# Gated cross-attention block with a top-8 routed expert feed-forward layer

A Trainium2 kernel in raw Bass, and a series of changes to it. Each change is traced through the code, then its result is given.

The kernel runs gated cross-attention over B batches, then a feed-forward layer in which each token goes to its top 8 of E experts, each taking at most C tokens. Queries and keys are split into bf16 planes, transposed on the tensor engine, multiplied once to find row maxima and again, shifted by them, to be exponentiated and multiplied with the values. While one batch is attended, the next is prepared, and the batch before it is normalised, routed and scattered by Pool into `slots`. An expert loop then reads `slots` through a ring of 16 buffers, applies the expert weights, and adds weighted rows into four DRAM accumulators that are summed into `xall` at the end. Each engine has its own program, and semaphore counts order every hand-over; weights of later experts are loaded over attention buffers once those are finished with.

## The inputs

The reference program's inputs, by name, type and shape:

~~~text
x: float32 [4, 256, 256]
ctx_1024: float32 [4, 256, 128]
fside_BxSx2_0: float32 [4, 256, 2]
g_xattn: float32 [1]
g_ffn: float32 [1]
L0_xattn_Wq: float32 [256, 256]
L0_xattn_Wkv: float32 [128, 512]
L0_xattn_Wout: float32 [256, 256]
L0_xattn_bout: float32 [256]
L0_ffn_router_weight: float32 [64, 256]
L0_ffn_gate_up_proj: float32 [64, 256, 192]
L0_ffn_down_proj: float32 [64, 96, 256]
~~~

## The kernel

This version passes the check below. Parts that the changes do not touch are left out, as marked.

~~~python
from contextlib import ExitStack
import concourse.bass as bass
from concourse import mybir
P = 128
F32 = mybir.dt.float32
BF16 = mybir.dt.bfloat16
U32 = mybir.dt.uint32
I32 = mybir.dt.int32
ALU = mybir.AluOpType
ACT = mybir.ActivationFunctionType
AX = mybir.AxisListType
PARTS = 64
PROD = 48
MAXROWS = 50
VCOLS = 32
LAG = 3
DEN = 8
ACCS = 4
RING = 16
CHUNK = 2
TOPK = 8
TWO_PI = 6.283185307179586
PI_F = 3.1415925
MAGIC = 12582912.0
def need(eng, sem, value):
    if isinstance(value, int) and value <= 0:
        return
    eng.wait_ge(sem, value)
def hold(eng, sem, value):
    eng.wait_ge(sem, value)
    eng.nop(nofuse=True)
class Links:
    def __init__(self, eng, sem, base):
        self.eng, self.sem, self.base, self.n = eng, sem, base, 0
    def link(self, ins):
        self.n += 1
        ins.then_inc(self.sem, 1)
        hold(self.eng, self.sem, self.base + self.n)
def two_part(v):
    hi = float(int(v * 256)) / 256
    return hi, v - hi
def flamingo(nc, x, ctx_1024, fside_BxSx2_0, g_xattn, g_ffn, L0_xattn_Wq, L0_xattn_Wkv, L0_xattn_Wout,
             L0_xattn_bout, L0_ffn_router_weight, L0_ffn_gate_up_proj, L0_ffn_down_proj, out):
    B, N, D = x.shape
    CD = ctx_1024.shape[2]
    HD = 8
    H = D // HD
    T = B * N
    NT = T // P
    TB = N // P
    G = H // 4
    E, _, I2 = L0_ffn_gate_up_proj.shape
    I = I2 // 2
    C = P
    DC = D // P
    ROW = D + E + 4
    ID = D + E
    ITEMS = B * G
    SCALE = float(HD) ** -0.5
    NSC = TB * TOPK
    HALF = HD // 4
    LATE = E // 4
    ROUND_IN = 16 * RING // CHUNK
# ... lines 64 to 71 left out
    slots = nc.dram_tensor("slots", [E * C, ROW], F32, kind="Internal").ap()
    acc = [nc.dram_tensor(f"acc{a}", [T + P, D], F32, kind="Internal").ap() for a in range(ACCS)]
    with ExitStack() as ctx:
        arena = (nc.sbuf_base + 63) // 64 * 64
        top = [arena]
        def at(name, shape, dt, offset):
            return nc.alloc_sbuf_tensor_at(name, shape, dt, offset=offset)
        def sb(name, shape, dt):
            n = 4 if dt != BF16 else 2
            for s in shape[1:]:
                n *= s
            here = top[0]
            top[0] = (here + n + 31) // 32 * 32
            return at(name, shape, dt, here)
        def sem(name):
            return ctx.enter_context(nc.semaphore(name))
        def psum(name, shape, dt):
            return ctx.enter_context(nc.psum_tensor(name, shape, dt))
# ... lines 90 to 93 left out
        end_of_weights = top[0]
        top[0] = late
        qsp = sb("qsp", [P, 2 * TB * H * PARTS], BF16)
        ksp = sb("ksp", [P, 2 * TB * H * PARTS], BF16)
        probs = sb("probs", [P, 2, 4 * 2 * N], F32)
        vaug = sb("vaug", [P, TB, H * VCOLS], F32)
        qT = sb("qT", [P, 4, 2 * N], BF16)
        kT = sb("kT", [P, 4, 2, 2 * N], BF16)
        qm = sb("qm", [P, 2, 2 * N], BF16)
        ksb = sb("ksb", [P, TB * D], F32)
        assert top[0] <= end_of_weights, (top[0], end_of_weights)
        top[0] = end_of_weights
        xall = sb("xall", [P, NT, D], F32)
        identf = sb("identf", [P, P], F32)
        identb = sb("identb", [P, P], BF16)
        before = sb("before", [P, P], BF16)
# ... lines 110 to 132 left out
        wrec = sb("wrec", [P, TB], F32)
        exp8 = sb("exp8", [P, TB, 8], F32)
        wsum = sb("wsum", [P, TB], F32)
        place = sb("place", [P, TB, E], F32)
        drop = sb("drop", [P, TB, E], F32)
        best8 = sb("best8", [P, TB, TOPK], F32)
        shared = top[0]
        qsb = sb("qsb", [P, TB * D], F32)
        rt = sb("rt", [P, TB * D], F32)
        vstage = sb("vstage", [P, TB, D], F32)
        rt2 = sb("rt2", [P, TB * D], F32)
        rest = sb("rest", [P, TB * D], F32)
        xn = sb("xn", [P, TB, D], F32)
        ctxc = sb("ctxc", [P, TB, CD], F32)
# ... lines 147 to 220 left out
        wrec_ready = sem("wrec_ready")
        weigh_links, weighed, seen_done = sem("weigh_links"), sem("weighed"), sem("seen_done")
        rows_ready = sem("rows_ready")
        scattered = sem("scattered")
        xe_in = [sem(f"xe_in{i}") for i in range(RING)]
        xeT_full, xeT_ready, gu_full, sg_ready, h_ready = (
            sem("xeT_full"), sem("xeT_ready"), sem("gu_full"), sem("sg_ready"), sem("h_ready"))
        hT_full, hT_ready, y_full, ye_ready = sem("hT_full"), sem("hT_ready"), sem("y_full"), sem("ye_ready")
        fin_in = [sem(f"fin_in{a}") for a in range(ACCS)]
        pool_links = sem("pool_links")
        fin_links, out_ready, out_done = sem("fin_links"), sem("out_ready"), sem("out_done")
        prep = ["ctxT", "xnT", "q", "kv0", "kv1"]
        SLOT = {0: ("ctxT", None, "xnT"), 1: ("q_a", None, "q"), 2: (None, None, "kv0"), 3: ("kv1", "attnT", "wout_a"),
                4: ("wout", None, None), 5: (None, "ynT", "logit"), 6: (None, None, "rank")}
        epi = ["attnT", "wout", "ynT", "logit", "rank"]
        SLOT_LAST = {3: (None, "attnT", "wout_a"), 4: ("wout", None, None), 5: ("ynT", "logit", None), 6: ("rank", None, None)}
        def jobs_of(names, slot):
            return [name for g in range(G) for name in slot.get(g, ()) if name in names]
        FIRST, MIDDLE, LAST, TAIL = jobs_of(prep, SLOT), jobs_of(prep + epi, SLOT), jobs_of(epi, SLOT_LAST), epi
        BASE1 = len(prep) + len(FIRST)
        BASE_LAST = BASE1 + (B - 2) * len(MIDDLE)
        BASE_TAIL = BASE_LAST + len(LAST)
        def use(region, b, name):
            if region == "pro":
                return ["ctxT", "kv0", "kv1", "xnT", "q"].index(name)
            if region == "first":
                return len(prep) + FIRST.index(name)
            if region == "middle":
                return BASE1 + (b - 1) * len(MIDDLE) + MIDDLE.index(name)
            if region == "last":
                return BASE_LAST + LAST.index(name)
            return BASE_TAIL + TAIL.index(name)
        def jobs_at(region, g):
            if region in ("last", "tail"):
                return SLOT_LAST.get(g, (None,) * 3) if region == "last" else (None,) * 3
            has = prep if region == "first" else prep + epi
            return [n if n and n.removesuffix("_a") in has else None for n in SLOT.get(g, (None,) * 3)]
# ... lines 258 to 263 left out
        def regions(eng, body):
            body("first", 0)
            with eng.Fori(1, B - 1) as b:
                body("middle", b)
            body("last", B - 1)
        def qm_by_act(region, g):
            return g >= 4 and region != "tail"
        def turn(eng, b, what, one, other, links, n):
            buf, done = (qsb, q_rot) if what == "q" else (ksb, k_rot)
            v = buf[:].rearrange("p (t h d) -> p t h d", t=TB, d=HD)
            pairs = buf[:].rearrange("p (t h f a) -> p t h f a", t=TB, h=H, a=2)
            crossed = other.rearrange("p (t h f a) -> p t h f a", t=TB, h=H, a=2)
            c = cosT[:, bass.ds(b * TB, TB), :].unsqueeze(2).to_broadcast([P, TB, H, HD])
            eng.tensor_tensor(one.rearrange("p (t h d) -> p t h d", t=TB, d=HD), v, c, ALU.mult)
            for o in range(2):
                s = sinT[:, bass.ds(b * TB, TB), o::2].unsqueeze(2).to_broadcast([P, TB, H, HD // 2])
                last = eng.tensor_tensor(crossed[:, :, :, :, o], pairs[:, :, :, :, 1 - o], s, ALU.mult)
            last.then_inc(links, 1)
            hold(eng, links, n)
            eng.tensor_tensor(buf[:], one, other, ALU.add).then_inc(done, 1)
        block = ctx.enter_context(nc.Block())
        @block.sync
        def _(sp):
            sp.dma_start(xall[:, 0:TB, :], xf[:, 0:TB, :]).then_inc(x_in, 16)
            sp.dma_start(ctxall[:, 0:TB, :], ctxf[:, 0:TB, :]).then_inc(ctx_in, 16)
            sp.dma_start(pos[:], posf).then_inc(pos_in, 16)
            sp.dma_start(wkv[:], L0_xattn_Wkv).then_inc(wkv_in, 16)
            sp.dma_start(wq[:], L0_xattn_Wq.rearrange("(p c) n -> p (c n)", c=DC)).then_inc(wq_in, 16)
            sp.dma_start(xall[:, TB:NT, :], xf[:, TB:NT, :]).then_inc(x_rest_in, 16)
            sp.dma_start(ctxall[:, TB:NT, :], ctxf[:, TB:NT, :]).then_inc(ctx_rest_in, 16)
            sp.dma_start(rw[:], L0_ffn_router_weight).then_inc(small_in, 16)
            sp.dma_start(gates[:, 0:1], g_xattn.partition_broadcast(P)).then_inc(small_in, 16)
            sp.dma_start(gates[:, 1:2], g_ffn.partition_broadcast(P)).then_inc(small_in, 16)
            sp.dma_start(boutg[:], L0_xattn_bout.partition_broadcast(P)).then_inc(small_in, 16)
            sp.dma_start(wout[:], L0_xattn_Wout.rearrange("(p c) n -> p (c n)", c=DC)).then_inc(wout_in, 16)
# ... lines 299 to 304 left out
            for a in range(ACCS):
                sp.dma_start(acc[a].rearrange("(t p) d -> p t d", p=P),
                             zrow[:, 0:D].unsqueeze(1).to_broadcast([P, NT + 1, D])).then_inc(acc_filled, 16)
            def load_gu(i):
                sp.dma_start(wgu[:, 8 * i:8 * i + 8, :], wgu_src[:, 8 * i:8 * i + 8, :]).then_inc(wgu_in[i], 16)
# ... lines 310 to 314 left out
            sp.wait_ge(slots_filled, 16)
            sp.wait_ge(acc_filled, 16 * ACCS)
            load_gu(early // 8)
            sp.wait_ge(pv_done, ITEMS)
            sp.wait_ge(qm_ready, ITEMS)
            def load_piece(e):
                sp.dma_start(wgu[:, e:e + CHUNK, :], wgu_src[:, e:e + CHUNK, :]).then_inc(wgu_late, 16)
            sp.wait_ge(scattered, 16 * NSC * (B - 1))
            for e in range(RING, 2 * RING, CHUNK):
                load_piece(e)
            sp.wait_ge(wgu_late, ROUND_IN)
            for e in range(2 * RING, 3 * RING, CHUNK):
                load_piece(e)
            sp.wait_ge(scattered, 16 * NSC * B)
            def load_slots(e, r):
                sp.dma_start(xe[:, r, :], slots[bass.ds(e * C, C), :]).then_inc(xe_in[r], 16)
            for r in range(RING):
                load_slots(r, r)
            def reload(it, r):
                sp.wait_ge(acc_done[r % ACCS], 16 * ((RING // ACCS) * (it - 1) + r // ACCS + 1))
                load_slots(it * RING + r, r)
            sp.wait_ge(wgu_late, 2 * ROUND_IN)
            for r in range(RING):
                if r % CHUNK == 0:
                    load_piece(3 * RING + r)
                reload(1, r)
            with sp.Fori(2, E // RING) as it:
                for r in range(RING):
                    reload(it, r)
            for a in range(ACCS):
                sp.wait_ge(acc_done[a], 16 * (E // ACCS))
                for h in range(2):
                    sp.dma_start(fin[a][:, h * 4:h * 4 + 4, :],
                                 acc[a].rearrange("(t p) d -> p t d", p=P)[:, h * 4:h * 4 + 4, :]).then_inc(fin_in[a], 16)
            for h in range(2):
                sp.wait_ge(out_ready, h + 1)
                sp.dma_start(of[:, h * 4:h * 4 + 4, :], xall[:, h * 4:h * 4 + 4, :]).then_inc(out_done, 16)
            sp.wait_ge(out_done, 32)
        @block.tensor
        def _(pe):
            pe.wait_ge(consts, 1)
            def bank_x(region, b, name):
                need(pe, psx_free, use(region, b, name))
            def do(region, b, name):
                name, _, half = name.partition("_")
# ... lines 360 to 408 left out
            def t1(b, g, par):
# ... lines 410 to 412 left out
                for src, o in ((qsp, 0), (ksp, 2 * N)):
                    for ct in range(2):
                        for t in range(TB):
                            col = par * (TB * H * PARTS) + t * H * PARTS + (4 * g + 2 * ct) * PARTS
                            last = pe.transpose(psT1[:, o + ct * N + t * P:o + ct * N + (t + 1) * P],
                                                src[:, bass.ds(col, P)], identb[:])
                last.then_inc(t1_full, 1)
            def logits(b, g, j):
                t, ct = j % 2, j // 2
                need(pe, max_done, b * H + 4 * g + j - 1)
                pe.matmul(psS[t][:], qT[:, g % 4, ct * N + t * P:ct * N + (t + 1) * P], kT[:, g % 4, ct, :],
                          start=True, stop=True).then_inc(s_full, 1)
            def t2(b, g, par):
                hold(pe, m_ready, b * G + g + 1)
                for ct in range(2):
                    for t in range(TB):
                        col = par * (TB * H * PARTS) + t * H * PARTS + (4 * g + 2 * ct) * PARTS
                        last = pe.transpose(psT2[:, ct * N + t * P:ct * N + (t + 1) * P],
                                            qsp[:, bass.ds(col, P)], identb[:])
                last.then_inc(t2_full, 1)
            def shifted(b, g, j):
                h, ct = j % 2, j // 2
                if j == 0:
                    pe.wait_ge(qm_ready, b * G + g + 1)
                need(pe, exp_done, b * H + 4 * g + j - 1)
                for kc in range(TB):
                    last = pe.matmul(psST[h][:, kc * N:(kc + 1) * N],
                                     kT[:, g % 4, ct, h * N + kc * P:h * N + (kc + 1) * P],
                                     qm[:, g % 2, ct * N:(ct + 1) * N], start=True, stop=True)
                last.then_inc(st_full, 1)
            def pv(b, g):
                pe.wait_ge(exp_done, b * H + 4 * g + 4)
                need(pe, normed, b * G + g)
                if g == 0:
                    pe.wait_ge(v_ready, b + 1)
                for kc in range(TB):
                    for j in range(4):
                        last = pe.matmul(psO[32 * j:32 * j + 32, 0:N],
                                         vaug[:, kc, (4 * g + j) * VCOLS:(4 * g + j + 1) * VCOLS],
                                         probs[:, g % 2, (2 * j + kc) * N:(2 * j + kc + 1) * N],
                                         start=(kc == 0), stop=(kc == TB - 1))
                last.then_inc(pv_done, 1)
            def ot(b, g):
                pe.wait_ge(ot_ready, b * G + g + 1)
                for t in range(TB):
                    last = pe.transpose(ps_ot[:, t * P:(t + 1) * P], otsb[:, g % 2, t * P:(t + 1) * P], identf[:])
                last.then_inc(ot_turned, 1)
            def step(region, b, g):
                one, two, three = (item(region, b, g, back) for back in range(1, LAG + 1))
                new = region != "tail"
                jobs = jobs_at(region, g)
                if new:
                    pe.wait_ge(qk_ready, b * G + g + 1)
                    logits(b, g, 0)
                    logits(b, g, 1)
                if one:
                    if two:
                        pe.wait_ge(qm_ready, two[0] * G + two[1] + 1)
                    t2(*one, one[0] % 2)
                if new and g < G - 1:
                    t1(b, g + 1, b % 2)
                if jobs[0]:
                    do(region, b, jobs[0])
                if new:
                    logits(b, g, 2)
                if two:
                    shifted(*two, 0)
                if new:
                    logits(b, g, 3)
                if two:
                    shifted(*two, 1)
                if new and g == G - 1 and region != "last":
                    t1(b + 1, 0, (b + 1) % 2)
                if jobs[1]:
                    do(region, b, jobs[1])
                if three:
                    pv(*three)
                if two:
                    shifted(*two, 2)
                    shifted(*two, 3)
                if three:
                    ot(*three)
                if jobs[2]:
                    do(region, b, jobs[2])
# ... lines 497 to 508 left out
            pe.wait_ge(wout_in, 16)
            pe.wait_ge(pads, 2)
            t1(0, 0, 0)
            def batch(region, b):
                for g in range(G):
                    step(region, b, g)
# ... lines 515 to 520 left out
            for s in (*wd_in, *wgu_in):
                pe.wait_ge(s, 16)
            def to_cols(e, par, r, rounds):
                pe.wait_ge(xe_in[r], 16 * rounds)
                need(pe, xeT_ready, e - 1)
                for c in range(DC):
                    last = pe.transpose(bank_xT[par][:, c * C:(c + 1) * C], xe[:, r, c:D:DC], identf[:])
                last.then_inc(xeT_full, 1)
# ... lines 529 to 535 left out
            def turn_h(e, par):
                pe.wait_ge(h_ready, e + 1)
                need(pe, hT_ready, e - 1)
                pe.transpose(bank_hT[par][0:I, 0:C], hsb[:, par, :], identf[:]).then_inc(hT_full, 1)
            def down(e, par):
                pe.wait_ge(hT_ready, e + 1)
                need(pe, ye_ready, e - 1)
                pe.matmul(bank_y[par][:, 0:D], hT[0:I, par, :], wd[0:I, e, :], start=True, stop=True).then_inc(y_full, 1)
            def estep(s, k, it=0):
                first, final = isinstance(s, int) and s < 1, isinstance(s, int) and s > E - 3
                if not final:
                    e = s + 2
                    to_cols(e, k % 2, (k + 2) % RING, it + (k + 2) // RING + 1)
                if not (isinstance(s, int) and (s + 1 < 0 or s + 1 >= E)):
                    gate_up(s + 1, (k + 1) % 2)
                if not (isinstance(s, int) and (s < 0 or s >= E)):
                    turn_h(s, k % 2)
                if not first:
                    down(s - 1, (k + 1) % 2)
            LOOPS = (E - 5) // RING
            for s in range(-2, 3):
                estep(s, s)
            with pe.Fori(0, LOOPS) as it:
                pe.wait_ge(wgu_late, ROUND_IN * (it + 1))
                for k in range(3, RING + 3):
                    estep(it * RING + k, k, it)
            for s in range(LOOPS * RING + 3, E + 1):
                estep(s, s)
        @block.scalar
        def _(act):
            def take_ctx(b):
                act.copy(ctxc[:], ctxall[:, bass.ds(b * TB, TB), :]).then_inc(ctxc_ready, 1)
            def do(region, b, name):
                if name in (None, "q_a", "wout_a", "wout", "logit", "rank"):
                    return
                act.wait_ge(psx_full, use(region, b, name) + 1)
                if name in ("xnT", "ynT"):
                    act.copy(xT[:].rearrange("p c n -> p (c n)"), psX[:]).then_inc(psx_free, 1)
                elif name == "ctxT":
                    act.copy(ctxT[:], psX[:, 0:N]).then_inc(psx_free, 1)
                elif name == "q":
                    need(act, q_rot, b + 1)
                    act.copy(qsb[:], psX[:]).then_inc(psx_free, 1)
                elif name in ("kv0", "kv1"):
                    t = int(name[2])
                    need(act, v_ready, b + 1)
                    act.copy(vstage[:, t, :], psX[:, D:2 * D]).then_inc(v_staged, 1)
                    need(act, k_rot, b + 1)
                    act.copy(ksb[:, t * D:(t + 1) * D], psX[:, 0:D]).then_inc(psx_free, 1)
                elif name == "attnT":
                    act.copy(attnT[:].rearrange("p c n -> p (c n)"), psX[:]).then_inc(psx_free, 1)
            def evac_qk(n, slot):
                act.wait_ge(t1_full, n + 1)
                act.copy(qT[:, slot, :], psT1[:, 0:2 * N])
                for h in range(2):
                    last = act.copy(kT[64 * h:64 * h + 64, slot, :, h * N:(h + 1) * N],
                                    psT1[64 * h:64 * h + 64, 2 * N:4 * N].rearrange("p (c n) -> p c n", c=2))
                last.then_inc(qk_ready, 1)
            def expo(b, g, j):
                act.wait_ge(st_full, b * H + 4 * g + j + 1)
                if j == 0:
                    need(act, pv_done, b * G + g - 1)
                act.activation(probs[:, g % 2, j * 2 * N:(j + 1) * 2 * N], psST[j % 2][:], ACT.Exp,
                               scale=SCALE).then_inc(exp_done, 1)
            def evac_qm(b, g):
                act.wait_ge(t2_full, b * G + g + 1)
                act.copy(qm[:, g % 2, :], psT2[:, 0:2 * N]).then_inc(qm_ready, 1)
            def evac_ot(b, g):
                act.wait_ge(pv_done, b * G + g + 1)
                act.copy(otsb[:, g % 2, :], psO[:, 0:N]).then_inc(ot_ready, 1)
            def copy_v(b):
                act.wait_ge(v_staged, TB * (b + 1))
                act.copy(vaug[:].rearrange("p t (h c) -> p (t h) c", c=VCOLS)[:, :, 0:HD],
                         vstage[:].rearrange("p t (h d) -> p (t h) d", d=HD)).then_inc(v_ready, 1)
            def weights_of(b):
                act.wait_ge(nbest_ready, b)
                need(act, weighed, b - 1)
                for t in range(TB):
                    act.activation(exp8[:, t, :], best[:, t, :], ACT.Exp, bias=nbest[:, t:t + 1],
                                   accum_out=wsum[:, t:t + 1])
                    last = act.activation(expl[:, t, :], logit[:, t, :], ACT.Exp, bias=nbest[:, t:t + 1])
                last.then_inc(expl_ready, 1)
            def step(region, b, g):
                one, two, three = (item(region, b, g, back) for back in range(1, LAG + 1))
                new = region != "tail"
                jobs = jobs_at(region, g)
                if g == 0 and region in ("first", "middle"):
                    take_ctx(b + 1)
                if (g == 7 and region == "middle") or (g == 6 and region == "last"):
                    weights_of(b)
                if new and g < G - 1:
                    evac_qk(b * G + g + 1, (g + 1) % 4)
                do(region, b, jobs[0])
                if one and qm_by_act(region, g):
                    evac_qm(*one)
                if two:
                    expo(*two, 0)
                    expo(*two, 1)
                do(region, b, jobs[1])
                if three:
                    evac_ot(*three)
                if new and g == G - 1 and region != "last":
                    evac_qk(b * G + G, 0)
                if new and g == 2:
                    copy_v(b)
                if two:
                    expo(*two, 2)
                    expo(*two, 3)
                do(region, b, jobs[2])
# ... lines 645 to 657 left out
            act.wait_ge(small_in, 64)
            act.activation(gates[:, 2:4], gates[:, 0:2], ACT.Tanh).then_inc(gates_ready, 1)
            act.wait_ge(ctx_rest_in, 16)
            evac_qk(0, 0)
            def batch(region, b):
                for g in range(G):
                    step(region, b, g)
# ... lines 665 to 670 left out
            def silu(e, par):
                act.wait_ge(gu_full, e + 1)
                need(act, h_ready, e - 1)
                act.activation(sg[:, par, :], bank_gu[par][:, 0:I], ACT.Silu).then_inc(sg_ready, 1)
            def weigh(e, r, rounds):
                act.wait_ge(y_full, e + 1)
                need(act, acc_done[r % ACCS], 16 * ((RING // ACCS) * rounds + r // ACCS))
                act.activation(ye[:, r % ACCS, :], bank_y[r % 2][:, 0:D], ACT.Copy,
                               scale=xe[:, r, bass.ds(D + e, 1)]).then_inc(ye_ready, 1)
            silu(0, 0)
            silu(1, 1)
            for r in range(RING):
                silu(r + 2, r % 2)
# ... lines 684 to 694 left out
        def _(dve):
            LS = Links(dve, stat_links, 0)
# ... lines 697 to 705 left out
            LT = Links(dve, table_links, 0)
# ... lines 707 to 720 left out
            LT.link(dve.tensor_scalar(cosr[:], cosr[:], PI_F, -PI_F, ALU.min, ALU.max))
            dve.tensor_scalar(red[:], red[:], PI_F, -PI_F, ALU.min, ALU.max).then_inc(tables, 1)
            def normalise(b, t):
                dve.tensor_scalar(xn[:, t, :], xall[:, bass.ds(b * TB + t, 1), :].rearrange("p a d -> p (a d)"),
                                  mv1[:, bass.ds(b * TB + t, 1), 0], rstd1[:, bass.ds(b * TB + t, 1)],
                                  ALU.subtract, ALU.mult).then_inc(xn_ready, 1)
            SPLIT_LINKS = 6
            def split(b, what, part):
# ... lines 729 to 734 left out
                def spread(ap, k):
                    return ap.unsqueeze(2).to_broadcast([P, n, k, HD])
                if part == 0:
                    dve.wait_ge(q_rot if what == "q" else k_rot, b + 1)
                    if what == "q":
                        dve.tensor_copy(to[:, :, PROD // HD, 0:2], zeros[:].unsqueeze(1).to_broadcast([P, n, 2]))
# ... lines 741 to 753 left out
                else:
                    dve.tensor_tensor(to[:, :, 5 if what == "q" else 2, :], r, to[:, :, 3, :],
                                      ALU.subtract).then_inc(split_done, 1)
            def row_max(b, g, j):
                dve.wait_ge(s_full, b * H + 4 * g + j + 1)
                if j == 0:
                    need(dve, m_ready, b * G + g - 1)
                t, ct = j % 2, j // 2
                dve.tensor_reduce(nmax[:, g % 2, t, 2 * ct:2 * ct + 2], psS[t][:].rearrange("p (h k) -> p h k", h=2), AX.X, ALU.max,
                                  negate=True).then_inc(max_done, 1)
            def store_max(b, g, part):
                size = TB * H * PARTS
                to = qsp[:, bass.ds((b % 2) * size, size)].rearrange("p (t h r) -> p t h r", t=TB, r=PARTS)
                to = to[:, :, 4 * g:4 * g + 4, :]
                if part == 0:
                    dve.wait_ge(max_done, b * H + 4 * g + 4)
                    dve.tensor_copy(to[:, :, :, PROD], nmax[:, g % 2]).then_inc(mhi_done, 1)
                else:
                    dve.wait_ge(mhi_done, b * G + g + 1)
                    dve.tensor_tensor(to[:, :, :, PROD + 1], nmax[:, g % 2], to[:, :, :, PROD],
                                      ALU.subtract).then_inc(m_ready, 1)
            def norm(b, g):
# ... lines 776 to 779 left out
                dve.tensor_tensor(attn[:, :, g * 32:(g + 1) * 32].rearrange("p t (j d) -> p t j d", d=HD),
                                  o[:, :, :, 0:HD], rden[:].unsqueeze(3).to_broadcast([P, TB, 4, HD]),
                                  ALU.mult).then_inc(normed, 1)
            def evac_qm(b, g):
                dve.wait_ge(t2_full, b * G + g + 1)
                dve.tensor_copy(qm[:, g % 2, :], psT2[:, 0:2 * N]).then_inc(qm_ready, 1)
            LN_LINKS, ROUTE_LINKS = 2, 6
            def residual(region, b, part):
                n = use(region, b, "wout")
                mine = xall[:, bass.ds((b - 1) * TB, TB), :]
                if part == 0:
                    dve.wait_ge(biased, b)
                    dve.wait_ge(psx_full, n + 1)
                    dve.scalar_tensor_tensor(mine, psX[:].rearrange("p (t d) -> p t d", t=TB), gates[:, 2:3], mine,
                                             ALU.mult, ALU.add).then_inc(psx_free, 1)
                elif part == 1:
                    hold(dve, psx_free, n + 1)
# ... lines 797 to 805 left out
                else:
                    dve.wait_ge(ln_links, (b - 1) * LN_LINKS + 2)
                    dve.tensor_scalar(mv2[:, :, 1], mv2[:, :, 1], 1e-5, None, ALU.add).then_inc(stats2, 1)
            def second_norm(b, t):
                dve.wait_ge(rstd2_ready, b)
                need(dve, scattered, 16 * NSC * (b - 1))
                dve.tensor_scalar(rows[:, t, 0:D], xall[:, bass.ds((b - 1) * TB + t, 1), :].rearrange("p a d -> p (a d)"),
                                  mv2[:, t, 0:1], rstd2[:, t:t + 1], ALU.subtract, ALU.mult).then_inc(y_ready, 1)
            def choose(region, b, part):
                n = use(region, b, "logit")
# ... lines 816 to 824 left out
                elif part == 2:
                    dve.wait_ge(route_links, links + 1)
                    dve.tensor_scalar(nbest[:], best[:, :, 0], -1.0, None, ALU.mult).then_inc(nbest_ready, 1)
                    for t in range(TB):
                        last = dve.match_replace(cut[:, t, :], best[:, t, :], logit[:, t, :], -3.0e38)
# ... lines 830 to 838 left out
            def place_choice(region, b, part):
# ... lines 840 to 842 left out
                if part == 0:
                    dve.wait_ge(psx_full, n + 1)
                    dve.tensor_scalar(drop[:], rank, float(C), 2.0 * E * C, ALU.is_ge, ALU.mult)
                    dve.tensor_tensor(place[:], rank, slot0[:].rearrange("p (t e) -> p t e", t=TB),
                                      ALU.add).then_inc(route_links, 1)
                elif part == 1:
                    dve.wait_ge(route_links, links + 1)
                    dve.tensor_tensor(place[:], place[:], drop[:], ALU.max).then_inc(psx_free, 1)
                elif part == 2:
                    dve.wait_ge(psx_free, n + 1)
                    dve.scalar_tensor_tensor(place[:], place[:], 1.0, chosen[:], ALU.add, ALU.mult).then_inc(route_links, 1)
                elif part == 3:
                    hold(dve, route_links, links + 2)
# ... lines 856 to 861 left out
            def factor(b):
                need(dve, weighed, b - 1)
                dve.wait_ge(expl_ready, b)
                dve.reciprocal(wrec[:], wsum[:]).then_inc(wrec_ready, 1)
            BESIDE = {0: (["n0"], [], ["n1"], [], []),
                      3: ([], [], [], ["q0"], ["q1"]),
# ... lines 868 to 871 left out
            BESIDE_LAST = {4: (["r0"], ["r1"], ["r2"], ["r3"], ["y0", "y1"]),
# ... lines 873 to 893 left out
            def step(region, b, g):
                one, three = item(region, b, g, 1), item(region, b, g, LAG)
                new = region != "tail"
                if new:
                    row_max(b, g, 0)
                beside(region, b, g, 0)
                if new:
                    row_max(b, g, 1)
                if one and not qm_by_act(region, g):
                    evac_qm(*one)
                beside(region, b, g, 1)
                if new:
                    row_max(b, g, 2)
                beside(region, b, g, 2)
                if new:
                    row_max(b, g, 3)
                if new:
                    store_max(b, g, 0)
                beside(region, b, g, 3)
                if new:
                    store_max(b, g, 1)
                if g == LAG and region in ("middle", "last"):
                    dve.wait_ge(psx_full, use(region, b, "attnT") + 1)
                if three:
                    norm(*three)
                beside(region, b, g, 4)
# ... lines 920 to 926 left out
            turn(dve, 0, "q", rest[:], probs[:, 0, 0:TB * D], turn_links, 1)
            dve.wait_ge(pads, 2)
            for what in ("q", "k"):
                for part in range(4):
# ... lines 931 to 934 left out
            def batch(region, b):
                for g in range(G):
                    step(region, b, g)
# ... lines 938 to 949 left out
            def evac_xT(e, par):
                dve.wait_ge(xeT_full, e + 1)
                need(dve, gu_full, e - 1)
                dve.tensor_copy(xeT[:, par, :], bank_xT[par][:, 0:DC * C]).then_inc(xeT_ready, 1)
            def times_up(e, par):
                dve.wait_ge(sg_ready, e + 1)
                need(dve, hT_full, e - 1)
                dve.tensor_tensor(hsb[:, par, :], bank_gu[par][:, I:I2], sg[:, par, :], ALU.mult).then_inc(h_ready, 1)
            def evac_hT(e, par):
                dve.wait_ge(hT_full, e + 1)
                need(dve, y_full, e - 1)
                dve.tensor_copy(hT[0:I, par, :], bank_hT[par][0:I, 0:C]).then_inc(hT_ready, 1)
            def estep(s, k):
                known = isinstance(s, int)
                if not (known and s + 2 >= E):
                    evac_xT(s + 2, k % 2)
                if not (known and (s + 1 < 0 or s + 1 >= E)):
                    times_up(s + 1, (k + 1) % 2)
                if not (known and (s < 0 or s >= E)):
                    evac_hT(s, k % 2)
            for s in range(-2, 3):
                estep(s, s)
            LOOPS = (E - 5) // RING
            with dve.Fori(0, LOOPS) as it:
                for k in range(3, RING + 3):
                    estep(it * RING + k, k)
            for s in range(LOOPS * RING + 3, E + 1):
                estep(s, s)
            L = Links(dve, fin_links, 0)
            for a in range(ACCS):
                dve.wait_ge(fin_in[a], 32)
                for h in range(2):
                    mine = xall[:, 4 * h:4 * h + 4, :]
                    last = dve.scalar_tensor_tensor(mine, fin[a][:, 4 * h:4 * h + 4, :], gates[:, 3:4], mine,
                                                    ALU.mult, ALU.add)
                    if a == ACCS - 1:
                        last.then_inc(out_ready, 1)
                if a < ACCS - 1:
                    L.link(last)
        @block.gpsimd
        def _(pool):
            LP = Links(pool, pool_links, 0)
            LP.link(pool.memset(zrow[:], 0.0))
            pool.iota(zrow[:, ID:ID + 1].bitcast(I32), [[0, 1]], base=T, channel_multiplier=1).then_inc(zrow_ready, 1)
            pool.memset(before[:], 0.0)
# ... lines 995 to 1003 left out
            def root1(tiles, n):
                pool.wait_ge(stats1, n)
                LP.link(pool.tensor_scalar(rstd1[:, tiles], mv1[:, tiles, 1], 1e-5, None, ALU.add))
                pool.tensor_tensor(rstd1[:, tiles], rstd1[:, tiles], half_neg[:, tiles], ALU.pow).then_inc(rstd1_ready, 1)
            root1(slice(0, TB), 1)
            pool.memset(k16[:, :, MAXROWS:PARTS].bitcast(F32), 0.0)
            pool.memset(k16[:, :, PROD:MAXROWS], 1.0)
            pool.memset(kT[:].bitcast(F32), 0.0).then_inc(pads, 1)
            pool.wait_ge(sin_done, 1)
            pool.wait_ge(psx_free, use("pro", -1, "kv1") + 1)
            turn(pool, 0, "k", rt[:], rt2[:], rope_links, 1)
            LP.link(pool.memset(vaug[:], 0.0))
            pool.memset(vaug[:].rearrange("p t (h c) -> p (t h) c", c=VCOLS)[:, :, DEN:DEN + 1], 1.0).then_inc(pads, 1)
            root1(slice(TB, NT), 2)
            pool.affine_select(out=before[:], in_=before[:], compare_op=ALU.is_ge, fill=1.0, base=0,
                               pattern=[[-1, P]], channel_multiplier=1)
# ... lines 1020 to 1034 left out
            def root(b):
                pool.wait_ge(stats2, b)
                pool.tensor_tensor(rstd2[:], mv2[:, :, 1], half_neg[:, 0:TB], ALU.pow).then_inc(rstd2_ready, 1)
            def scatter(region, b):
                need(pool, scattered, 16 * NSC * (b - 1))
                hold(pool, rows_ready, b)
                pool.tensor_copy(rows[:, :, ID].bitcast(I32), ids[:, bass.ds((b - 1) * TB, TB)]).then_inc(rows_ready, 1)
                pool.wait_ge(chosen_ready, b)
                pool.wait_ge(expl_ready, b)
                pool.tensor_tensor(wbuf[:], expl[:], chosen[:], ALU.mult).then_inc(weigh_links, 1)
                pool.wait_ge(wrec_ready, b)
                hold(pool, weigh_links, b)
                pool.tensor_tensor(rows[:, :, D:ID], wbuf[:], wrec[:].unsqueeze(2).to_broadcast([P, TB, E]),
                                   ALU.mult).then_inc(weighed, 1)
                hold(pool, psx_full, use(region, b, "rank") + 1)
                pool.tensor_tensor(seen[:], seen[:], chosenb[:, 0, :], ALU.add).then_inc(seen_done, 1)
                hold(pool, seen_done, 2 * b - 1)
                pool.tensor_tensor(seen[:], seen[:], chosenb[:, 1, :], ALU.add).then_inc(seen_done, 1)
                pool.wait_ge(weighed, b)
                pool.wait_ge(rows_ready, b + 1)
                hold(pool, idx_ready, b)
                for t in range(TB):
                    for k in range(TOPK):
                        pool.indirect_dma_start(out=slots, out_offset=bass.IndirectOffsetOnAxis(ap=idx[:, t, k:k + 1], axis=0),
                                                in_=rows[:, t, :], in_offset=None, bounds_check=E * C - 1,
                                                oob_is_err=False).then_inc(scattered, 16)
            def bias(b):
                hold(pool, xn_ready, TB * (b + 1))
                mine = xall[:, bass.ds(b * TB, TB), :]
                pool.tensor_tensor(mine, mine, boutg[:].unsqueeze(1).to_broadcast([P, TB, D]), ALU.add).then_inc(biased, 1)
            pool.wait_ge(gates_ready, 1)
            LP.link(pool.tensor_scalar(boutg[:], boutg[:], gates[:, 2:3], None, ALU.mult))
            bias(0)
            def batch(region, b):
# ... lines 1069 to 1072 left out
                if region != "first":
                    root(b)
                    scatter(region, b)
                else:
                    pool.wait_ge(slots_filled, 16)
            regions(pool, batch)
            root(B)
            scatter("tail", B)
            def add_rows(e, r, rounds):
                pool.wait_ge(ye_ready, e + 1)
                hold(pool, acc_done[r % ACCS], 16 * ((RING // ACCS) * rounds + r // ACCS))
                pool.indirect_dma_start(out=acc[r % ACCS],
                                        out_offset=bass.IndirectOffsetOnAxis(ap=xe[:, r, ID:ID + 1].bitcast(U32), axis=0),
                                        in_=ye[:, r % ACCS, :], in_offset=None, bounds_check=T + P - 1, oob_is_err=True,
                                        compute_op=ALU.add).then_inc(acc_done[r % ACCS], 16)
            pool.wait_ge(acc_filled, 16 * ACCS)
            with pool.Fori(0, E // RING) as it:
                for r in range(RING):
                    add_rows(it * RING + r, r, it)
_INS = ["x", "ctx_1024", "fside_BxSx2_0", "g_xattn", "g_ffn", "L0_xattn_Wq", "L0_xattn_Wkv", "L0_xattn_Wout",
        "L0_xattn_bout", "L0_ffn_router_weight", "L0_ffn_gate_up_proj", "L0_ffn_down_proj"]
def kernel(**inputs):
    import numpy as _np
    import concourse.bacc as _bacc
    from concourse import mybir as _mybir
    from concourse.bass_utils import run_bass_kernel_spmd as _run
    nc = _bacc.Bacc("TRN2", target_bir_lowering=False, num_devices=1)
    arrays, args = {}, []
    for name in _INS:
        a = _np.ascontiguousarray(inputs[name])
        arrays[f"in_{name}"] = a
        args.append(nc.dram_tensor(f"in_{name}", a.shape, _mybir.dt.from_np(a.dtype), kind="ExternalInput").ap())
    shape = inputs["x"].shape
    out = nc.dram_tensor("out_0", shape, _mybir.dt.float32, kind="ExternalOutput").ap()
    flamingo(nc, *args, out)
    r = _run(nc, [arrays], core_ids=[0])
    return r.results[0]["out_0"]
~~~

## The check

Each version is built for the chip and then run in the instruction-level simulator with its race detector on. The run must end, and the outputs must be finite and agree with the reference within bounds. A version can fail by a data race (a PSUM bank conflict among them), a semaphore race, a deadlock, NaN or inf, wrong values, a read of memory that it has not written, or a refusal by the build. The simulator fills memory that was never written with NaN and refuses most reads of bytes that still belong to an earlier tile.

## Change 1, to the kernel above

~~~diff
--- before.py
+++ after.py
@@ -97,9 +97,9 @@
         ksp = sb("ksp", [P, 2 * TB * H * PARTS], BF16)
         probs = sb("probs", [P, 2, 4 * 2 * N], F32)
         vaug = sb("vaug", [P, TB, H * VCOLS], F32)
-        qT = sb("qT", [P, 4, 2 * N], BF16)
-        kT = sb("kT", [P, 4, 2, 2 * N], BF16)
+        qk = sb("qk", [P, 4, 4 * N], BF16)
         qm = sb("qm", [P, 2, 2 * N], BF16)
+        qsb = sb("qsb", [P, TB * D], F32)
         ksb = sb("ksb", [P, TB * D], F32)
         assert top[0] <= end_of_weights, (top[0], end_of_weights)
         top[0] = end_of_weights
@@ -137,7 +137,6 @@
         drop = sb("drop", [P, TB, E], F32)
         best8 = sb("best8", [P, TB, TOPK], F32)
         shared = top[0]
-        qsb = sb("qsb", [P, TB * D], F32)
         rt = sb("rt", [P, TB * D], F32)
         vstage = sb("vstage", [P, TB, D], F32)
         rt2 = sb("rt2", [P, TB * D], F32)
@@ -418,10 +417,13 @@
                                                 src[:, bass.ds(col, P)], identb[:])
                 last.then_inc(t1_full, 1)
             def logits(b, g, j):
-                t, ct = j % 2, j // 2
+                a, ct = 64 * (j % 2), j // 2
                 need(pe, max_done, b * H + 4 * g + j - 1)
-                pe.matmul(psS[t][:], qT[:, g % 4, ct * N + t * P:ct * N + (t + 1) * P], kT[:, g % 4, ct, :],
-                          start=True, stop=True).then_inc(s_full, 1)
+                for t in range(TB):
+                    last = pe.matmul(psS[j % 2][:, t * N:(t + 1) * N],
+                                     qk[a:a + PARTS, g % 4, ct * N + t * P:ct * N + (t + 1) * P],
+                                     qk[a:a + PARTS, g % 4, 2 * N + ct * N:2 * N + (ct + 1) * N], start=True, stop=True)
+                last.then_inc(s_full, 1)
             def t2(b, g, par):
                 hold(pe, m_ready, b * G + g + 1)
                 for ct in range(2):
@@ -431,14 +433,14 @@
                                             qsp[:, bass.ds(col, P)], identb[:])
                 last.then_inc(t2_full, 1)
             def shifted(b, g, j):
-                h, ct = j % 2, j // 2
+                a, ct = 64 * (j % 2), j // 2
                 if j == 0:
                     pe.wait_ge(qm_ready, b * G + g + 1)
                 need(pe, exp_done, b * H + 4 * g + j - 1)
                 for kc in range(TB):
-                    last = pe.matmul(psST[h][:, kc * N:(kc + 1) * N],
-                                     kT[:, g % 4, ct, h * N + kc * P:h * N + (kc + 1) * P],
-                                     qm[:, g % 2, ct * N:(ct + 1) * N], start=True, stop=True)
+                    last = pe.matmul(psST[j % 2][:, kc * N:(kc + 1) * N],
+                                     qk[a:a + PARTS, g % 4, 2 * N + ct * N + kc * P:2 * N + ct * N + (kc + 1) * P],
+                                     qm[a:a + PARTS, g % 2, ct * N:(ct + 1) * N], start=True, stop=True)
                 last.then_inc(st_full, 1)
             def pv(b, g):
                 pe.wait_ge(exp_done, b * H + 4 * g + 4)
@@ -586,11 +588,7 @@
                     act.copy(attnT[:].rearrange("p c n -> p (c n)"), psX[:]).then_inc(psx_free, 1)
             def evac_qk(n, slot):
                 act.wait_ge(t1_full, n + 1)
-                act.copy(qT[:, slot, :], psT1[:, 0:2 * N])
-                for h in range(2):
-                    last = act.copy(kT[64 * h:64 * h + 64, slot, :, h * N:(h + 1) * N],
-                                    psT1[64 * h:64 * h + 64, 2 * N:4 * N].rearrange("p (c n) -> p c n", c=2))
-                last.then_inc(qk_ready, 1)
+                act.copy(qk[:, slot, :], psT1[:]).then_inc(qk_ready, 1)
             def expo(b, g, j):
                 act.wait_ge(st_full, b * H + 4 * g + j + 1)
                 if j == 0:
@@ -758,8 +756,7 @@
                 dve.wait_ge(s_full, b * H + 4 * g + j + 1)
                 if j == 0:
                     need(dve, m_ready, b * G + g - 1)
-                t, ct = j % 2, j // 2
-                dve.tensor_reduce(nmax[:, g % 2, t, 2 * ct:2 * ct + 2], psS[t][:].rearrange("p (h k) -> p h k", h=2), AX.X, ALU.max,
+                dve.tensor_reduce(nmax[:, g % 2, :, j], psS[j % 2][:].rearrange("p (t k) -> p t k", t=TB), AX.X, ALU.max,
                                   negate=True).then_inc(max_done, 1)
             def store_max(b, g, part):
                 size = TB * H * PARTS
@@ -1007,8 +1004,7 @@
                 pool.tensor_tensor(rstd1[:, tiles], rstd1[:, tiles], half_neg[:, tiles], ALU.pow).then_inc(rstd1_ready, 1)
             root1(slice(0, TB), 1)
             pool.memset(k16[:, :, MAXROWS:PARTS].bitcast(F32), 0.0)
-            pool.memset(k16[:, :, PROD:MAXROWS], 1.0)
-            pool.memset(kT[:].bitcast(F32), 0.0).then_inc(pads, 1)
+            pool.memset(k16[:, :, PROD:MAXROWS], 1.0).then_inc(pads, 1)
             pool.wait_ge(sin_done, 1)
             pool.wait_ge(psx_free, use("pro", -1, "kv1") + 1)
             turn(pool, 0, "k", rt[:], rt2[:], rope_links, 1)
~~~

The change replaces `qT` and the half-zeroed `kT` with one buffer `qk`, contracts each head over 64 partitions, and moves `qsb` into the space that later holds weights. Two things are to be checked: whether each head's rows in `qk`, scores in `psS` and column in `nmax` belong together, and whether every access to `qsb` ends before weights are loaded over its bytes.

Each transpose in `t1` takes 128 columns from `(4 * g + 2 * ct) * PARTS`, which is two heads of 64. Head `4 * g + 2 * ct` lands on partitions 0–63 of `psT1` and the next on 64–127, queries below column 2N and keys above. `act.copy(qk[:, slot, :], psT1[:])` keeps that layout. In `logits`, `a, ct = 64 * (j % 2), j // 2` selects head `4 * g + j` in both operands. Its two matmuls fill separate halves of `psS[j % 2]`, and `s_full` rises on the second; the Trainium skill's PSUM page states that matmuls complete in program order. `row_max` writes `nmax[:, g % 2, :, j]`, the tile-by-head order that `store_max` copies. `shifted` uses the same `a`, so all three belong together.

`SLOT_LAST` has no `q`, so `qsb` is last filled for batch B - 1, during batch B - 2. `turn` ends in `q_rot`, `split` waits for it and writes `qsp`, and from there `t1_full`, `qk_ready`, `st_full` and `exp_done` lead to `pv_done`. `sp.wait_ge(pv_done, ITEMS)` precedes every `load_piece`, so the weights arrive after the last access.

Verdict: it passes the check.

Result: the version passed the check.

## Change 2, to the kernel above

~~~diff
--- before.py
+++ after.py
@@ -16,6 +16,7 @@
 LAG = 3
 DEN = 8
 ACCS = 4
+FINAL = 8
 RING = 16
 CHUNK = 2
 TOPK = 8
@@ -281,6 +282,10 @@
             last.then_inc(links, 1)
             hold(eng, links, n)
             eng.tensor_tensor(buf[:], one, other, ALU.add).then_inc(done, 1)
+        def acc_of(e):
+            return e % ACCS if e < E - FINAL else ACCS - 2 + e % 2
+        def additions(a, e):
+            return sum(acc_of(x) == a for x in range(e))
         block = ctx.enter_context(nc.Block())
         @block.sync
         def _(sp):
@@ -342,7 +347,7 @@
                 for r in range(RING):
                     reload(it, r)
             for a in range(ACCS):
-                sp.wait_ge(acc_done[a], 16 * (E // ACCS))
+                sp.wait_ge(acc_done[a], 16 * additions(a, E))
                 for h in range(2):
                     sp.dma_start(fin[a][:, h * 4:h * 4 + 4, :],
                                  acc[a].rearrange("(t p) d -> p t d", p=P)[:, h * 4:h * 4 + 4, :]).then_inc(fin_in[a], 16)
@@ -674,7 +679,10 @@
                 act.activation(sg[:, par, :], bank_gu[par][:, 0:I], ACT.Silu).then_inc(sg_ready, 1)
             def weigh(e, r, rounds):
                 act.wait_ge(y_full, e + 1)
-                need(act, acc_done[r % ACCS], 16 * ((RING // ACCS) * rounds + r // ACCS))
+                if isinstance(e, int) and e >= ACCS:
+                    act.wait_ge(acc_done[acc_of(e - ACCS)], 16 * additions(acc_of(e - ACCS), e - ACCS + 1))
+                else:
+                    need(act, acc_done[r % ACCS], 16 * ((RING // ACCS) * rounds + r // ACCS))
                 act.activation(ye[:, r % ACCS, :], bank_y[r % 2][:, 0:D], ACT.Copy,
                                scale=xe[:, r, bass.ds(D + e, 1)]).then_inc(ye_ready, 1)
             silu(0, 0)
@@ -1079,16 +1087,20 @@
             root(B)
             scatter("tail", B)
             def add_rows(e, r, rounds):
+                a = acc_of(e) if isinstance(e, int) else r % ACCS
                 pool.wait_ge(ye_ready, e + 1)
-                hold(pool, acc_done[r % ACCS], 16 * ((RING // ACCS) * rounds + r // ACCS))
-                pool.indirect_dma_start(out=acc[r % ACCS],
+                hold(pool, acc_done[a], 16 * (additions(a, e) if isinstance(e, int) else
+                                              (RING // ACCS) * rounds + r // ACCS))
+                pool.indirect_dma_start(out=acc[a],
                                         out_offset=bass.IndirectOffsetOnAxis(ap=xe[:, r, ID:ID + 1].bitcast(U32), axis=0),
                                         in_=ye[:, r % ACCS, :], in_offset=None, bounds_check=T + P - 1, oob_is_err=True,
-                                        compute_op=ALU.add).then_inc(acc_done[r % ACCS], 16)
+                                        compute_op=ALU.add).then_inc(acc_done[a], 16)
             pool.wait_ge(acc_filled, 16 * ACCS)
-            with pool.Fori(0, E // RING) as it:
+            with pool.Fori(0, E // RING - 1) as it:
                 for r in range(RING):
                     add_rows(it * RING + r, r, it)
+            for r in range(RING):
+                add_rows(E - RING + r, r, E // RING - 1)
 _INS = ["x", "ctx_1024", "fside_BxSx2_0", "g_xattn", "g_ffn", "L0_xattn_Wq", "L0_xattn_Wkv", "L0_xattn_Wout",
         "L0_xattn_bout", "L0_ffn_router_weight", "L0_ffn_gate_up_proj", "L0_ffn_down_proj"]
 def kernel(**inputs):
~~~

The change sends the last eight experts' additions to the last two accumulators only, and unrolls the final round of `add_rows`. Two things are to be checked: whether every wait on `acc_done` in `weigh` names the accumulator and count of the addition that last read that `ye` slot, and whether `add_rows` starts each addition only after the previous one into the same accumulator has landed.

With E = 64, `acc_of` gives `e % 4` below 56, then 2 and 3 alternately. The `ye` slot of expert `e` was last read by the addition of `e - 4`. For an integer `e` from 4 on, `weigh` asks for the additions into that expert's accumulator through `e - 4`: at 60, accumulator 2 at 16 * 15; at 63, accumulator 3 at 16 * 16. A loop's `e` keeps `(RING // ACCS) * rounds + r // ACCS`, exact while `e - 4` is below 56. `silu` is issued two experts ahead, and experts 64 and 65 do not exist, so the last round is no loop trip and its `e` are integers. Every wait names the right addition.

In `add_rows` the loop covers experts 0–47, where `r % ACCS` and the old count are exact. For 48–63, `additions(a, e)` counts every earlier addition into `a`: 14 before expert 56, 17 before 63. One addition per accumulator is in flight, so each count stands for definite experts. The totals are 14, 14, 18 and 18, the 224, 224, 288 and 288 that `sp` awaits, while `reload` reaches only expert 47.

Verdict: it passes the check.

Result: the version passed the check.

## Change 3, on top of change 2

~~~diff
--- before.py
+++ after.py
@@ -16,7 +16,7 @@
 LAG = 3
 DEN = 8
 ACCS = 4
-FINAL = 8
+FINAL = 7
 RING = 16
 CHUNK = 2
 TOPK = 8
@@ -283,9 +283,10 @@
             hold(eng, links, n)
             eng.tensor_tensor(buf[:], one, other, ALU.add).then_inc(done, 1)
         def acc_of(e):
-            return e % ACCS if e < E - FINAL else ACCS - 2 + e % 2
+            return e % ACCS if e < E - FINAL else 1 + (e - E + FINAL) % (ACCS - 1)
         def additions(a, e):
             return sum(acc_of(x) == a for x in range(e))
+        by_end = sorted(range(ACCS), key=lambda a: max(e for e in range(E) if acc_of(e) == a))
         block = ctx.enter_context(nc.Block())
         @block.sync
         def _(sp):
@@ -346,15 +347,15 @@
             with sp.Fori(2, E // RING) as it:
                 for r in range(RING):
                     reload(it, r)
-            for a in range(ACCS):
+            for n, a in enumerate(by_end):
                 sp.wait_ge(acc_done[a], 16 * additions(a, E))
-                for h in range(2):
-                    sp.dma_start(fin[a][:, h * 4:h * 4 + 4, :],
-                                 acc[a].rearrange("(t p) d -> p t d", p=P)[:, h * 4:h * 4 + 4, :]).then_inc(fin_in[a], 16)
-            for h in range(2):
-                sp.wait_ge(out_ready, h + 1)
-                sp.dma_start(of[:, h * 4:h * 4 + 4, :], xall[:, h * 4:h * 4 + 4, :]).then_inc(out_done, 16)
-            sp.wait_ge(out_done, 32)
+                for b in range(B):
+                    sp.dma_start(fin[a][:, b * TB:(b + 1) * TB, :],
+                                 acc[a].rearrange("(t p) d -> p t d", p=P)[:, b * TB:(b + 1) * TB, :]).then_inc(fin_in[a], 16)
+            for b in range(B):
+                sp.wait_ge(out_ready, b + 1)
+                sp.dma_start(of[:, b * TB:(b + 1) * TB, :], xall[:, b * TB:(b + 1) * TB, :]).then_inc(out_done, 16)
+            sp.wait_ge(out_done, 16 * B)
         @block.tensor
         def _(pe):
             pe.wait_ge(consts, 1)
@@ -983,17 +984,15 @@
                     estep(it * RING + k, k)
             for s in range(LOOPS * RING + 3, E + 1):
                 estep(s, s)
-            L = Links(dve, fin_links, 0)
-            for a in range(ACCS):
-                dve.wait_ge(fin_in[a], 32)
-                for h in range(2):
-                    mine = xall[:, 4 * h:4 * h + 4, :]
-                    last = dve.scalar_tensor_tensor(mine, fin[a][:, 4 * h:4 * h + 4, :], gates[:, 3:4], mine,
-                                                    ALU.mult, ALU.add)
-                    if a == ACCS - 1:
-                        last.then_inc(out_ready, 1)
-                if a < ACCS - 1:
-                    L.link(last)
+            for n, a in enumerate(by_end):
+                last_one = n == ACCS - 1
+                for some in (slice(b * TB, (b + 1) * TB) for b in range(B)) if last_one else (slice(0, NT),):
+                    dve.wait_ge(fin_in[a], 16 * (some.stop // TB))
+                    if n:
+                        dve.wait_ge(fin_links, n)
+                    mine = xall[:, some, :]
+                    dve.scalar_tensor_tensor(mine, fin[a][:, some, :], gates[:, 3:4], mine, ALU.mult,
+                                             ALU.add).then_inc(out_ready if last_one else fin_links, 1)
         @block.gpsimd
         def _(pool):
             LP = Links(pool, pool_links, 0)
~~~

The change spreads the last seven experts over three accumulators, collects accumulators in finishing order, and splits the closing loads and stores by batch. Two things are to be checked: whether `fin_in[a]` at `16 * (some.stop // TB)` proves that the rows in `some` have landed, and whether `additions` gives the exact `acc_done` count for each accumulator in `by_end`.

The last experts of accumulators 0 to 3 are 56, 63, 61 and 62, so `by_end` is 0, 2, 3, 1. For each accumulator `sp` issues B = 4 loads back to back, all with `.then_inc(fin_in[a], 16)` and no wait between them. For the first three, `some` is `slice(0, NT)`; with NT = 8 and TB = 2 the wait is 64, the sum of all four loads. For accumulator 1 the waits are 16, 32, 48 and 64. A load's 16 is made of single increments from engines that finish independently, and the Trainium skill's DMA page says that a later DMA's early increments can fill an earlier one's count. So `fin_in[1]` at 16 does not prove that tiles 0 and 1 have landed, and the first `scalar_tensor_tensor` on `fin[1]` may read stale rows.

Below 57 the accumulators receive 15, 14, 14 and 14 experts; the last seven add 0, 3, 2 and 2. `additions` therefore gives 240, 272, 256 and 256, and `add_rows` increments by the same `acc_of`, so these counts are exact. The shared `fin_in[1]` is a semaphore race.

Verdict: it fails with a semaphore race.

Result: the version failed with a semaphore race.

~~~text
SemaphoreRace: DVE (I-5579) waits for semaphore $204 fin_in1 >= 16, which can be met by SP (I-446) (incremented it to 16) and also by SP (I-449) (incremented it to 64): on hardware the wait may pass after either.
~~~

## Change 4, on top of change 1

~~~diff
--- before.py
+++ after.py
@@ -558,7 +558,6 @@
             for s in range(-2, 3):
                 estep(s, s)
             with pe.Fori(0, LOOPS) as it:
-                pe.wait_ge(wgu_late, ROUND_IN * (it + 1))
                 for k in range(3, RING + 3):
                     estep(it * RING + k, k, it)
             for s in range(LOOPS * RING + 3, E + 1):
@@ -607,10 +606,7 @@
                          vstage[:].rearrange("p t (h d) -> p (t h) d", d=HD)).then_inc(v_ready, 1)
             def weights_of(b):
                 act.wait_ge(nbest_ready, b)
-                need(act, weighed, b - 1)
                 for t in range(TB):
-                    act.activation(exp8[:, t, :], best[:, t, :], ACT.Exp, bias=nbest[:, t:t + 1],
-                                   accum_out=wsum[:, t:t + 1])
                     last = act.activation(expl[:, t, :], logit[:, t, :], ACT.Exp, bias=nbest[:, t:t + 1])
                 last.then_inc(expl_ready, 1)
             def step(region, b, g):
~~~

The change removes the tensor engine's `wgu_late` wait from the expert loop, and removes from `weights_of` the `weighed` wait and the activation writing `exp8` and `wsum`. Two things are to be checked: whether `gate_up` reads each piece of `wgu` only after `load_piece` has landed it, and whether `wsum` holds the batch's sums when `factor` takes its reciprocal.

`ROUND_IN` is 128, eight pieces at 16 each. The deleted wait asked for 128, 256 and 384 before three trips whose `gate_up` calls reach experts 19, 35 and 51. `sp` waits for `2 * ROUND_IN` before any `reload`, and `to_cols` waits on `xe_in`, so the pieces through expert 47 stay ordered. The pieces of experts 48–63 go out between the `reload(1, r)` calls. `xe_in` counts slot loads, and with the 384 gone the order of these pieces rests on the slot loads that `sp` issues behind them. These pieces are read in the expert loop, which runs behind all batches.

In `weights_of` the deleted activation carried `accum_out=wsum[:, t:t + 1]`; `sb("wsum", [P, TB], F32)` only reserves the bytes. What remains writes `expl` and raises `expl_ready`. In batch 1, `factor` needs `weighed` at 0 and `expl_ready` at 1, so it goes ahead, and `dve.reciprocal(wrec[:], wsum[:])` reads sums that were never stored. This happens during attention, before the expert loop starts, so the unwritten `wsum` is met first.

Verdict: it reads memory that it has not written, or goes out of bounds.

Result: the version read memory that it had not written, or went out of bounds.

~~~text
RuntimeError: Attempt to read data for sbuf tensor wsum_88 (id: 45) accessed memory that's uninitialized
~~~
